# A change to a kernel

A Trainium2 kernel in Tile. Each change is traced through the code before it is run; then its result is given, and at the end why.

## The inputs

From the reference program:

~~~python
kernel_name = 'mk_seq_preln_d4_jaxref_r8_f404c4'
~~~

The reference program's inputs, by name, type and shape:

~~~text
L0_attn_x: float32 [8, 512, 128]
L0_attn_Wq: float32 [128, 128]
L0_attn_gq: float32 [128]
L0_attn_bq: float32 [128]
L0_attn_Wk: float32 [128, 128]
L0_attn_gk: float32 [128]
L0_attn_bk: float32 [128]
L0_attn_Wv: float32 [128, 128]
L0_attn_gv: float32 [128]
L0_attn_bv: float32 [128]
L0_attn_Wp: float32 [128, 128]
L0_attn_bp: float32 [128]
L0_ffn_Wm: float32 [128, 128]
L0_ffn_bm: float32 [128]
L0_ffn_expert_emb: float32 [16, 16]
L0_ffn_W1: float32 [16, 16, 64]
L0_ffn_b1: float32 [16, 64]
L0_ffn_W2: float32 [16, 64, 16]
L0_ffn_b2: float32 [16, 16]
L0_ffn_Wo: float32 [128, 128]
L0_ffn_bo: float32 [128]
L1_attn_w_qkv: float32 [384, 128]
L1_attn_w_out: float32 [128, 128]
L1_ffn_index_b: int32 [256]
L1_ffn_index_t: int32 [256]
L1_ffn_sw1: float32 [64, 128]
L1_ffn_sb1: float32 [64]
L1_ffn_sw2: float32 [64, 128]
L1_ffn_sb2: float32 [64]
L1_ffn_sw3: float32 [128, 64]
L1_ffn_sb3: float32 [128]
L1_ffn_s_ln_g: float32 [64]
L1_ffn_s_ln_b: float32 [64]
L1_ffn_sg_w: float32 [1, 128]
L1_ffn_sg_b: float32 [1]
L1_ffn_eg_w: float32 [8, 128]
L1_ffn_eg_b: float32 [8]
L1_ffn_exp_bias: float32 [8]
L1_ffn_ew1: float32 [8, 64, 128]
L1_ffn_eb1: float32 [8, 64]
L1_ffn_ew2: float32 [8, 64, 128]
L1_ffn_eb2: float32 [8, 64]
L1_ffn_ew3: float32 [8, 128, 64]
L1_ffn_eb3: float32 [8, 128]
L1_ffn_sel_ln_g: float32 [64]
L1_ffn_sel_ln_b: float32 [64]
L2_attn_q_w: float32 [16, 64, 128]
L2_attn_q_b: float32 [16, 1, 64]
L2_attn_k_w: float32 [16, 64, 128]
L2_attn_k_b: float32 [16, 1, 64]
L2_attn_v_w: float32 [16, 64, 128]
L2_attn_v_b: float32 [16, 1, 64]
L2_attn_l_w: float32 [128, 1024]
L2_attn_l_b: float32 [1, 128]
L2_ffn_expert_weights: float32 [1024, 2]
L2_ffn_expert_indices: int32 [1024, 2]
L2_ffn_w1_A: float32 [512, 128]
L2_ffn_w1_B: float32 [512, 512]
L2_ffn_w2_A: float32 [512, 512]
L2_ffn_w2_B: float32 [512, 128]
L3_attn_W1: float32 [128, 128]
L3_attn_W2: float32 [128, 128]
L3_attn_bias: float32 [128]
L3_attn_embeddings_table: float32 [21, 128]
L3_ffn_w_gate: float32 [352, 128]
L3_ffn_w_up: float32 [352, 128]
L3_ffn_w_down: float32 [128, 352]
~~~

## The kernel

This version passes the check below. Parts that the changes do not touch are left out, as marked.

~~~python
from types import SimpleNamespace
from contextlib import ExitStack, contextmanager
import numpy as np
import concourse.bacc as bacc
import concourse.bass as bass
import concourse.tile as tile
from concourse import mybir
from concourse.bass_utils import run_bass_kernel_spmd
F32 = mybir.dt.float32
I32 = mybir.dt.int32
U32 = mybir.dt.uint32
AF = mybir.ActivationFunctionType
ALU = mybir.AluOpType
AX = mybir.AxisListType
P = 128
D = 128
NB = 8
TB = 512
J = TB // P
NT = NB * J
# ... lines 21 to 41 left out
def _layout(w):
# ... lines 43 to 77 left out
    blobs["a2"] = {
# ... lines 79 to 85 left out
    blobs["f2"] = {
# ... lines 87 to 89 left out
        "w2b": _rows(w["L2_ffn_w2_B"]),
# ... lines 91 to 97 left out
    blobs["l3w"] = {
# ... lines 99 to 101 left out
        "down": w["L3_ffn_w_down"],
# ... lines 103 to 123 left out
        at, spans[blob] = 0, {}
# ... lines 125 to 129 left out
def body(ctx, tc, dram, spans, x_in, ib, it, ic, ei, out):
    nc = tc.nc
    const = ctx.enter_context(tc.tile_pool(name="const", bufs=1))
    resid = ctx.enter_context(tc.tile_pool(name="resid", bufs=1))
    stat = ctx.enter_context(tc.tile_pool(name="stat", bufs=3))
    norm = ctx.enter_context(tc.tile_pool(name="norm", bufs=2))
# ... lines 136 to 139 left out
            name="psum", bufs=1, space=bass.MemoryType.PSUM, reuse_waits="tile"
# ... lines 141 to 147 left out
    def bank(tag="one"):
        if tag == "one" and "own" in banks:
            return banks["own"]
        return banks["pool"].tile([P, TB], F32, tag=tag, name="ps1", bufs=banks["tags"][tag])
# ... lines 152 to 154 left out
        rows, cols = dram[blob].shape
# ... lines 156 to 158 left out
    x = [resid.tile([P, J, D], F32, tag=f"x{b}", name=f"x{b}") for b in range(NB)]
    c = load("c", nc.scalar)
    c.update(load("ce", nc.scalar, first))
    for b in range(NB):
# ... lines 163 to 180 left out
    f2, a2 = {}, {}
# ... lines 182 to 196 left out
    def mm(out_, lhs, rhs, start=True, stop=True):
        nc.tensor.matmul(out_, lhs, rhs, start=start, stop=stop)
    def by_token(terms, bias, width=D, tiles=J):
        ps = bank()
        pv = ps[:, : tiles * width].rearrange("p (j n) -> p j n", j=tiles)
        n = len(terms)
        for j in range(tiles):
            for i, (lhs, rhs) in enumerate(terms):
                last = bias is None and j == tiles - 1 and i == n - 1
                mm(pv[:, j, :], lhs(j), rhs, start=(j == 0 and i == 0), stop=last)
        if bias is not None:
            mm(pv, ones, bias.unsqueeze(1).to_broadcast([1, tiles, width]), start=False, stop=True)
        return pv
    def add_to_residual(b, pv):
        nc.vector.tensor_tensor(x[b], x[b], pv, ALU.add)
    def cols(t, j):
        return t[:, j * P : (j + 1) * P]
    def layer0():
        with ExitStack() as st:
# ... lines 216 to 220 left out
            h = once.tile([P, NB, TB], F32, tag="h", name="h")
            acc = once.tile([P, NB, TB], F32, tag="acc", name="acc")
            depth = once.tile([P, NB, TB], F32, tag="depth", name="depth")
            gates = [tc.dram_tile([P, TB], F32, name=f"gates{b}") for b in range(NB)]
# ... lines 225 to 227 left out
            l0 = [{} for _ in range(NB)]
# ... lines 229 to 259 left out
            def stats(b):
# ... lines 261 to 271 left out
            def turned(b):
                ps = bank()
                for j in range(J):
                    nc.tensor.transpose(cols(ps, j), l0[b]["xn"][:, j, :], ident)
                l0[b]["xt"] = norm.tile([P, TB], F32, tag="xt", name="xt")
                nc.scalar.copy(l0[b]["xt"], ps)
            def project(b):
                for k, name in enumerate(("wv", "wq", "wk")):
                    ps = bank()
                    mm(ps, a0[name], l0[b]["xt"])
# ... lines 282 to 303 left out
            def turn_v(b):
                ps = bank()
# ... lines 306 to 309 left out
            def gram(b):
                vt = l0[b]["vt"]
                ps = bank()
                for j in range(J):
                    mm(ps[:, :P], cols(vt, j), cols(vt, j), start=(j == 0), stop=(j == J - 1))
# ... lines 315 to 318 left out
            def gram_out(b):
                ps = bank()
                mm(ps[:, :P], l0[b]["vv"], a0["wp"])
                l0[b]["m"] = ap.tile([P, P], F32, tag="m", name="m")
                nc.vector.tensor_copy(l0[b]["m"], ps[:, :P])
            def attended(b):
                m = l0[b]["m"]
                add_to_residual(b, by_token([(lambda j: cols(hs[1][:, b, :], j), m)], None))
            def hidden(b):
                ps = bank()
                mm(ps, f0["wm"], l0[b]["xt"])
                nc.scalar.activation(h[:, b, :], ps, AF.Identity, bias=f0["bm"])
            def logits(b):
                ps = bank()
                for j in range(J):
                    mm(cols(ps, j), h[:, b, j * P : (j + 1) * P], emb_f)
# ... lines 335 to 340 left out
            def choice(b):
# ... lines 342 to 370 left out
                ps = bank()
# ... lines 372 to 388 left out
            ):
                hs = [hp.tile([P, NB, TB], F32, tag=f"h{k}", name=f"h{k}") for k in range(3)]
                bst = [hp.tile([P, NB, 6], F32, tag=f"bst{k}", name=f"bst{k}") for k in range(3)]
                def run(stages, iterations):
                    for i in iterations:
                        for f, lag in stages:
                            if 0 <= i + lag < NB:
                                f(i + lag)
                run(
                    (
                        (scale, 2),
                        (stats, 3),
# ... lines 401 to 404 left out
                    range(-3, NB + 2),
# ... lines 406 to 408 left out
                run(
                    (
# ... lines 411 to 415 left out
                        (stats, 0),
# ... lines 417 to 423 left out
                        (lambda b: keep_clock(6), -3 - NB // 2),
                    ),
                    range(-4, NB + 3),
# ... lines 427 to 431 left out
            wp = st.enter_context(tc.tile_pool(name="f0", bufs=2))
# ... lines 433 to 441 left out
            def first_half(b, e):
                hm = wp.tile([P, 4, TB], F32, tag="hm", name="hm", bufs=3)
                p1, p3 = bank("first"), threes[e % 2]
                for i in (1, 2, 3, 0):
                    r = slice(32 * i, 32 * (i + 1))
                    mm(
# ... lines 448 to 455 left out
            def second_half(b, e, hm, gs):
                po = bank()
                for i in range(4):
                    mm(
# ... lines 460 to 467 left out
                if (b, e) == (NB - 1, 15):
                    l0[b]["last"] = pr
                elif e > 0:
                    nc.gpsimd.tensor_tensor(acc[:, b, :], acc[:, b, :], pr, ALU.add)
            def finish(b):
                terms = [(lambda j: acc[:, b, j * P : (j + 1) * P], f0["wo"])]
                if "last" in l0[b]:
                    terms.append((lambda j: cols(l0[b]["last"], j), f0["wo"]))
                add_to_residual(b, by_token(terms, None))
            def places():
                for name, src, n, dst in (("fb", idx_bc, 256, at_row), ("fc", idx_col, 2, at_col)):
# ... lines 479 to 481 left out
                    for k, size in ((0, NB), (1, TB)):
# ... lines 483 to 512 left out
            units = [(b, e) for b in range(NB) for e in range(16)]
            with tc.manual_schedule():
                gs = {}
                choices = [(choice(b), 16 * (b - 1) - 5) for b in range(1, NB)]
# ... lines 517 to 531 left out
                def fetch(done):
                    k = len(gs)
                    if k < 4 * NB and k // 4 in written and (k < 3 or 4 * (k - 2) <= done):
# ... lines 535 to 557 left out
                finish(NB - 1)
# ... lines 559 to 582 left out
    def scaled(dst, src, by, n, j0=0):
# ... lines 584 to 592 left out
    t = [{} for _ in range(NB)]
    def stats(b):
# ... lines 595 to 599 left out
    def turned(pool, tag, src, bufs=2):
        ps = bank()
# ... lines 602 to 606 left out
    def turn_(b):
        t[b]["xt"] = turned(norm, "xt", t[b]["xn"])
    def first_norms():
        stats(0)
        yield "V"
        stats(1)
# ... lines 613 to 626 left out
    def keep_clock(n):
        ps = bank()
        for _ in range(n):
            mm(cols(ps, 0), ident, ident)
# ... lines 631 to 638 left out
    def layer1():
        with tc.tile_pool(name="l1", bufs=2) as wp, tc.tile_pool(name="l1c", bufs=1) as once:
# ... lines 641 to 647 left out
            def project_q(b):
                pq = bank()
                mm(pq, l1["wqkv"][:, :P], t[b]["xt"])
                t[b]["eq"] = exponential("q", pq, [P, TB])
# ... lines 652 to 656 left out
            def project_kv(b):
                pk = bank2()
                pkv = pk.rearrange("p a (j n) -> p (a j) n", j=2)
                for j in range(J):
                    mm(pkv[:, j, :], cols(t[b]["xt"], j), l1["wqkv"][:, P:])
# ... lines 662 to 669 left out
            def gather(b):
                ps = bank()
                for j in range(J):
                    mm(
# ... lines 674 to 684 left out
            def attend(b):
                po = bank2()
                for j in range(J):
                    mm(
# ... lines 689 to 706 left out
            def turn_o(b):
                ps = bank()
# ... lines 709 to 712 left out
            def output(b):
                ot = t[b]["ot"]
                add_to_residual(b, by_token([(lambda j: cols(ot, j), l1["wout"])], None))
# ... lines 716 to 725 left out
            def gated(z, pv, n):
                s = wp.tile([P, J, 64], F32, tag="s", name="s")
                nc.scalar.activation(s[:, :n, :], pv[:, :, :64], AF.Tanh, scale=0.5)
                def rest_of_it():
                    nc.vector.scalar_tensor_tensor(
                        s[:, :n, :], s[:, :n, :], 1.0, pv[:, :, :64], ALU.add, ALU.mult
                    )
                    nc.vector.scalar_tensor_tensor(
                        z, s[:, :n, :], 0.5, pv[:, :, 64:], ALU.mult, ALU.mult
                    )
                return rest_of_it
            def f_product(b):
# ... lines 738 to 740 left out
                t[b]["gated"] = gated(t[b]["z"], pv, J)
            def f_gate(b):
                f_product(b)
                t[b]["gated"]()
# ... lines 745 to 749 left out
            def z_turned(zn, i, n):
                ps = bank()
# ... lines 752 to 777 left out
            def chosen_biases():
                c_["two"] = [bank2(), bank2()]
                for m in range(2):
                    for k, name in enumerate(("eb1", "eb2")):
                        mm(c_["two"][m][:, k, :], ones, rows[name], stop=False)
# ... lines 783 to 788 left out
            def chosen_products():
                xm = once.tile([P, 256], F32, tag="xm", name="xm")
                ps = bank()
# ... lines 792 to 794 left out
                ps = bank()
                g9 = ps[:, :18].rearrange("p (m e) -> p m e", m=2)
                for m in range(2):
                    mm(g9[:, m, :], cols(xm, m), l1["gates"], start=(m == 0), stop=False)
                mm(
# ... lines 800 to 806 left out
                for m in range(2):
                    two = c_["two"][m]
                    mm(two[:, 0, :], cols(xm, m), l1["ew1"], start=False)
                    mm(two[:, 1, :], cols(xm, m), l1["ew2"], start=False)
# ... lines 811 to 815 left out
                c_["gated"] = gated(c_["zs"][:, 2:, :], pz, 2)
# ... lines 817 to 820 left out
                c_["one"] = one = once.tile(wide, F32, tag="one", name="one")
# ... lines 822 to 829 left out
                    at = wp.tile([P, 8], U32, tag="at", name="at")
# ... lines 831 to 841 left out
            def chosen_shared():
                c_["gated"]()
# ... lines 844 to 855 left out
            def chosen_mix():
# ... lines 857 to 865 left out
                pp = bank()
# ... lines 867 to 882 left out
            def chosen_turn():
# ... lines 884 to 886 left out
                for m in range(2):
# ... lines 888 to 894 left out
                    pt = bank()
# ... lines 896 to 900 left out
                    pts.append(zte)
            def chosen_out():
# ... lines 903 to 908 left out
                po = bank()
                for m in range(2):
                    pom = po[:, m * D : (m + 1) * D]
                    for i in range(4):
                        mm(
# ... lines 914 to 919 left out
                    mm(
# ... lines 921 to 931 left out
            stages = (
# ... lines 933 to 938 left out
                (stats, 2),
# ... lines 940 to 953 left out
            with tc.manual_schedule():
# ... lines 955 to 959 left out
                for i in range(NB):
                    for f, lag in stages:
                        if 0 <= i + lag < NB and (f, i) != (turn_, 0):
# ... lines 963 to 1008 left out
                t[6]["gated"]()
# ... lines 1010 to 1015 left out
                t[7]["gated"]()
# ... lines 1017 to 1034 left out
                t[0]["next"] = turned(norm, "xt", xn)
# ... lines 1036 to 1048 left out
    def fp4_scale(pool, src, blocks, bufs=1):
# ... lines 1050 to 1078 left out
    def late_weights(wp):
        for name in ("gate", "up", "down"):
            n = I3 if name == "down" else 3 * D
# ... lines 1082 to 1088 left out
            ps = bank()
            if name == "down":
                for i, w in chunks:
                    nc.tensor.transpose(ps[:w, i * P : (i + 1) * P], wq[:, i * P : i * P + w], ident)
                wt["down"] = const.tile([P, 3, P], F32, tag="wd", name="wd")
                nc.vector.tensor_copy(
                    wt["down"][:, :2, :], ps[:, : 2 * P].rearrange("p (i n) -> p i n", i=2)
                )
                nc.vector.tensor_copy(wt["down"][:96, 2, :], ps[:96, 2 * P : 3 * P])
# ... lines 1098 to 1117 left out
        yield "P"
        pg = bank()
        nc.tensor.transpose(pg[:64, :P], gate.rearrange("p t e -> p (t e)"), ident)
        gt = norm.tile([P, J, D], F32, tag="xn", name="gt")[:64, 0, :]
        nc.vector.tensor_copy(gt, pg[:64, :P])
        for t in range(8):
            nc.sync.dma_start(
                gates2[:, t // J, (t % J) * P : (t % J + 1) * P], gt[8 * t : 8 * (t + 1), :]
            )
        yield "V"
    def late():
        with tc.tile_pool(name="a2", bufs=2) as wp, tc.tile_pool(name="l3", bufs=1) as lp:
            N = NB * 8
            qb = wp.tile([P, 8], F32, tag="qb", name="qb", bufs=1)
            xts, vs_, qks, exs, outs = {}, {}, {}, {}, {}
            steps = {}
            def at(frame, hook, *fs):
                steps.setdefault((frame, hook), []).extend(fs)
            def hook(frame, kind):
                for f in steps.pop((frame, kind), ()):
                    f()
            def norm_steps(b, dst, bias=None, part=(0, J)):
                t = {}
                tiles = range(*part)
                js = slice(*part)
                def stats():
                    s6 = stat.tile([P, J, 6], F32, tag="s6", name="s6")
                    t["mv"] = mv = stat.tile([P, J, 2], F32, tag="mv", name="mv")
                    t["rs"] = rs = stat.tile([P, J], F32, tag="rs", name="rs")
                    for j in tiles:
                        nc.vector.bn_stats(s6[:, j, :], x[b][:, j, :])
                    for j in tiles:
                        nc.vector.bn_aggr(mv[:, j, :], s6[:, j, :])
                    t["nb"] = nb = stat.tile([P, J], F32, tag="nb", name="nb")
                    nc.vector.tensor_scalar(nb[:, js], mv[:, js, 0], -1.0, None, ALU.mult)
                    rstd_(rs[:, js], mv[:, js, 1])
                    nc.gpsimd.tensor_tensor(nb[:, js], nb[:, js], rs[:, js], ALU.mult)
                def scale():
                    rs, nb = t["rs"], t["nb"]
                    t["xn"] = xn = norm.tile([P, J, D], F32, tag="xn", name="xn")
                    for j in tiles:
                        nc.scalar.activation(
                            xn[:, j, :],
                            x[b][:, j, :],
                            AF.Identity,
                            bias=nb[:, j : j + 1],
                            scale=rs[:, j : j + 1],
                        )
                    if bias is not None:
                        nc.gpsimd.tensor_tensor(
                            x[b][:, js, :],
                            x[b][:, js, :],
                            bc[bias].unsqueeze(1).to_broadcast([P, len(tiles), D]),
                            ALU.add,
                        )
                def turn_():
                    ps = bank()
                    for j in tiles:
                        nc.tensor.transpose(cols(ps, j), t["xn"][:, j, :], ident)
                    nc.scalar.copy(dst(), ps[:, part[0] * P : part[1] * P])
                return stats, scale, turn_, t
            def new_xt(b):
                def make():
                    xts[b] = wp.tile([P, TB], F32, tag="xt", name="xt")
                    return xts[b]
                return make
# ... lines 1184 to 1190 stand in the diff
                            pv[:, j, :],
                            cols(xts[b], j),
                            cols(a2["v"], cc),
                            start=(j == 0),
                            stop=(j == J - 1),
                        )
                    vs_[n] = v = wp.tile([P, J, P], F32, tag="v", name="v")
                    bias = cols(bc["vb"], cc).unsqueeze(1).to_broadcast([P, J, P])
                    nc.vector.tensor_tensor(v, pv, bias, ALU.add)
# ... lines 1200 to 1208 stand in the diff
                    nc.vector.tensor_scalar(k, pk, a2["kb"][:, cc : cc + 1], None, ALU.add)
                    qks[n] = q, k
            def scores(n, half, between):
                q, k = qks[n]
                if half == 0:
                    ex = {}
                    sm = wp.tile([P, J, 2], F32, tag="sm", name="sm")
                    vs = wp.tile([P, J, 2, 64], F32, tag="vs", name="vs")
                    exs[n] = ex, sm, vs
                ex, sm, vs = exs[n]
                tiles = (2 * half, 2 * half + 1)
                made = {}
                for kt in tiles:
                    ps = bank2()
                    for i in range(2):
                        r = slice(64 * i, 64 * (i + 1))
                        mm(ps[:, i, :], k[r, kt * P : (kt + 1) * P], q[r, :])
                    nm = wp.tile([P, 2], F32, tag="nm", name="nm", bufs=4)
                    nc.vector.tensor_reduce(nm, ps, AX.X, ALU.max, negate=True)
                    made[kt] = ps, nm
                for kt in tiles:
                    ps, nm = made[kt]
                    ex[kt] = wp.tile([P, 2, TB], F32, tag="ex", name="ex", bufs=7)
                    for i in range(2):
                        nc.scalar.activation(
                            ex[kt][:, i, :],
                            ps[:, i, :],
                            AF.Exp,
                            bias=nm[:, i : i + 1],
                            accum_out=sm[:, kt, i : i + 1],
                        )
                    if kt == tiles[0]:
                        between()
            def weigh(n, half):
                ex, sm, vs = exs[n]
                tiles = slice(2 * half, 2 * half + 2)
                nc.vector.reciprocal(sm[:, tiles, :], sm[:, tiles, :])
                nc.gpsimd.tensor_tensor(
                    vs[:, tiles, :, :],
                    vs_[n][:, tiles, :].rearrange("p j (i n) -> p j i n", i=2),
                    sm[:, tiles, :].unsqueeze(3).to_broadcast([P, 2, 2, 64]),
                    ALU.mult,
                )
            def context(n):
                ex, sm, vs = exs.pop(n)
                ps = bank("c")
                for kt in range(J):
                    for i in range(2):
                        mm(
                            ps[64 * i : 64 * (i + 1), :],
                            vs[:, kt, i, :],
                            ex[kt][:, i, :],
                            start=(kt == 0),
                            stop=(kt == J - 1),
                        )
                ct = wp.tile([P, TB], F32, tag="ct", name="ct")
                nc.scalar.copy(ct, ps)
                return ct
            def output(n, ct):
                b, cc = divmod(n, 8)
                if cc == 0:
                    outs[b] = bank("o")
                for j in range(J):
                    mm(
                        cols(outs[b], j),
                        cols(ct, j),
                        cols(a2["l"], cc),
                        start=(cc == 0 and j == 0),
                        stop=(cc == 7 and j == J - 1),
                    )
                if cc == 7 and n < N - 1:
                    add_to_residual(b, outs[b].rearrange("p (j d) -> p j d", j=J))
            w1b = f2["w1b"].rearrange("p (c f) -> p c f", c=4)
            w2a = f2["w2a"].rearrange("p (f e) -> p f e", f=4)
            ges = {}
            def fetch(b):
                ges[b] = lp.tile([P, 4, TB], F32, tag="ge", name="ge")
                for i in range(2):
                    nc.sync.dma_start(
                        ges[b][64 * i : 64 * (i + 1), :, :],
                        gates2.rearrange("(c i) b t -> i b c t", i=2)[i, b]
                        .unsqueeze(0)
                        .to_broadcast([64, 4, TB]),
                    )
            def experts(b, xt, meanwhile):
                cg = lp.tile([P, 4, TB], F32, tag="cg", name="cg")
                hms, pcs = {}, {}
                def low(cc):
                    pa = bank()
                    mm(pa, cols(f2["w1a"], cc), xt)
                    a = lp.tile([P, TB], F32, tag="lowa", name="lowa", bufs=2)
                    nc.vector.tensor_copy(a, pa)
                    return a
                def up(cc, a, fs):
                    for f in fs:
                        hms[cc, f] = wp.tile([P, 2, TB], F32, tag="ex", name="hm", bufs=7)
                        p1 = bank2()
                        for i in range(2):
                            r = slice(64 * i, 64 * (i + 1))
                            mm(p1[:, i, :], w1b[r, cc, f * P : (f + 1) * P], a[r, :])
                        nc.scalar.activation(hms[cc, f], p1, AF.Gelu)
                def down(cc, fs):
                    if fs[0] == 0:
                        pcs[cc] = bank("c")
                    for f in fs:
                        for i in range(2):
                            e = 2 * cc + i
                            mm(
                                pcs[cc][64 * i : 64 * (i + 1), :],
                                w2a[:, f, e * 64 : (e + 1) * 64],
                                hms[cc, f][:, i, :],
                                start=(f == 0),
                                stop=(f == 3),
                            )
                    if fs[-1] == 3:
                        nc.vector.tensor_tensor(cg[:, cc, :], pcs[cc], ges[b][:, cc, :], ALU.mult)
                a = low(0)
                for cc in range(5):
                    nxt = low(cc + 1) if cc < 3 else None
                    for fs in ((0, 1), (2, 3)):
                        if cc < 4:
                            up(cc, a, fs)
                        if cc == 0 and fs[0] == 0:
                            meanwhile()
# ... lines 1333 to 1351 stand in the diff
            def tap_weights():
                w = lp.tile([P, 4, TB], F32, tag="cg", name="tapw")
                for k, i in enumerate(turned_taps):
                    tap_w[i] = w[:, k // 4, (k % 4) * P : (k % 4 + 1) * P]
                    yield lambda i=i: nc.scalar.activation(
                        tap_w[i], l3["w2"], AF.Copy, scale=l3["taps"][:, i : i + 1]
                    )
            def shared3(b):
                t = {}
                def xp():
                    if "xp" not in t:
                        t["xp"] = lp.tile([P, pad + TB], F32, tag="xp", name="xp", bufs=2)
                        nc.gpsimd.memset(t["xp"][:, :pad], 0.0)
                    return t["xp"]
                def tile_(name, make):
                    if name not in t:
                        t[name] = make()
                    return t[name]
                return xp, tile_
            def layer3(b, xp, tile_, part=(0, J), conv_bank="one", h_tag="h"):
                t = {}
                j0, j1 = part
                lo, hi = j0 * P, j1 * P
                n = hi - lo
                whole = part == (0, J)
                pairs = range(j0 // 2, j1 // 2)
                def block(tag, bufs=1):
                    return lambda: lp.tile([P, TB], F32, tag=tag, name=tag, bufs=bufs)
                def tap(i):
                    return xp()[:, pad - i + lo : pad - i + hi], l3["taps"][:, i : i + 1]
                def conv_v(*taps):
                    acc = tile_("acc", block("acc", 2))[:, lo:hi]
                    for i in taps:
                        src, w = tap(i)
                        if "acc" in t:
                            nc.vector.scalar_tensor_tensor(acc, src, w, acc, ALU.mult, ALU.add)
                        else:
                            nc.vector.tensor_scalar(acc, src, w, None, ALU.mult)
                        t["acc"] = acc
                def conv_s(*taps):
                    for i in taps:
                        src, w = tap(i)
                        if "acs" not in t:
                            t["acs"] = p = tile_("acs", block("acs", 2))[:, lo:hi]
                            nc.scalar.activation(p, src, AF.Copy, scale=w)
                        else:
                            p = block("prod", 3)()[:, :n]
                            nc.scalar.activation(p, src, AF.Copy, scale=w)
                            nc.gpsimd.tensor_tensor(t["acs"], t["acs"], p, ALU.add)
                def conv_p(*taps):
                    t["conv"] = ps = bank(conv_bank)
                    for j in range(j0, j1):
                        for i in (0, *taps):
                            mm(
                                cols(ps, j),
                                xp()[:, pad - i + j * P : pad - i + (j + 1) * P],
                                tap_w[i] if i else l3["w1"],
                                start=(j == j0 and i == 0),
                                stop=False,
                            )
                def join():
                    nc.vector.tensor_tensor(t["acc"], t["acc"], t["acs"], ALU.add)
                def added(ps):
                    nc.vector.tensor_tensor(
                        x[b][:, j0:j1, :],
                        x[b][:, j0:j1, :],
                        ps[:, lo:hi].rearrange("p (j d) -> p j d", d=D),
                        ALU.add,
                    )
                def conv_out():
                    if "conv" not in t:
                        conv_p()
                    for j in range(j0, j1):
                        mm(
# ... lines 1426 to 1432 left out
                def quant_x1():
                    src = t2["xn"][:, j0:j1, :].rearrange("p j d -> p (j d)")
                    t["fx"] = fp4_scale(lp, src, n // 16, 1 if whole else 2)
                def quant_x2():
                    t["xq"] = t["fx"][1].rearrange("p n k -> p (n k)")
                    fp4_round(lp, t["xq"], *t["fx"], n // 16)
                def turn_x():
                    ps = bank()
                    for j in range(j1 - j0):
                        nc.tensor.transpose(cols(ps, j), cols(t["xq"], j), ident)
                    t["xt"] = xt = tile_("xt", block("xt3", 2))[:, lo:hi]
                    nc.scalar.copy(xt, ps[:, :n])
# ... lines 1445 to 1449 left out
                    return flat[:, : J * I3].rearrange("p (j i) -> p j i", j=J)
                def gated(j):
                    h = tile_("h", h_tile)
                    if whole:
                        pg, pu = bank(), bank()
                    else:
                        two = bank2()
                        pg, pu = two[:, 0, :], two[:, 1, :]
                    mm(pg[:, :I3], cols(t["xt"], j - j0), wt["gate"])
                    mm(pu[:, :I3], cols(t["xt"], j - j0), wt["up"])
                    s = lp.tile([P, I3], F32, tag="s", name="s", bufs=2)
                    nc.scalar.activation(s, pg[:, :I3], AF.Tanh, scale=0.5)
                    def rest():
                        nc.vector.scalar_tensor_tensor(s, s, 1.0, pg[:, :I3], ALU.add, ALU.mult)
                        nc.vector.scalar_tensor_tensor(
                            h[:, j, :], s, 0.5, pu[:, :I3], ALU.mult, ALU.mult
                        )
                    t["rest", j] = rest
                def gated_v(j):
                    t.pop(("rest", j))()
                def pair(i):
                    h = tile_("h", h_tile)
                    return h[:, 2 * i : 2 * i + 2, :].rearrange("p j i -> p (j i)")
                def quant_h1(i):
                    t["fh", i] = fp4_scale(lp, pair(i), 44)
                def quant_h2(i):
                    fp4_round(lp, pair(i), *t["fh", i], 44)
                def quant_h2_tile(i, j):
                    sc, a = t["fh", i]
                    k = slice(22 * j, 22 * (j + 1))
                    h = tile_("h", h_tile)
                    fp4_round(lp, h[:, 2 * i + j, :], sc[:, k], a[:, k, :], 22)
                def turn_h(i):
                    h = tile_("h", h_tile)
                    ht = tile_("ht", lambda: lp.tile([P, J, 3, P], F32, tag="ht", name="ht"))
                    for j in (2 * i, 2 * i + 1):
                        pt = bank()
                        for k, w in chunks:
                            nc.tensor.transpose(
                                pt[:w, k * P : (k + 1) * P], h[:, j, k * P : k * P + w], ident
                            )
                        nc.scalar.copy(
                            ht[:, j, :2, :], pt[:, : 2 * P].rearrange("p (i n) -> p i n", i=2)
                        )
                        nc.scalar.copy(ht[:96, j, 2, :], pt[:96, 2 * P : 3 * P])
                def down():
                    ht = tile_("ht", None)
                    po = bank()
                    for j in range(j0, j1):
                        for k, w in chunks:
                            mm(
                                cols(po, j),
                                ht[:w, j, k, :],
                                wt["down"][:w, k, :],
                                start=(j == j0 and k == 0),
                                stop=(j == j1 - 1 and k == 2),
                            )
                    added(po)
                    nc.sync.dma_start(
                        out[b * TB + lo : b * TB + hi, :].rearrange("(j p) d -> p j d", p=P),
                        x[b][:, j0:j1, :],
                    )
                stats, scale, turn_, _ = norm_steps(
                    b, lambda: xp()[:, pad + lo : pad + hi], "b3", part
                )
                stats2, scale2, _, t2 = norm_steps(b, None, None, part)
# ... lines 1516 to 1558 stand in the diff
            start = [8 * b + (9 if b < 2 else 8) for b in range(NB)]
            experts_after = {}
            for b in range(2):
                made = {}
                def make(made=made):
                    made["xt"] = lp.tile([P, TB], F32, tag="xt3", name="xt3", bufs=2)
                    return made["xt"]
                stats, scale, turn_, _ = norm_steps(b, make)
                at(8 * b + 9, "V", stats)
                at(8 * b + 9, "G", scale)
                at(8 * b + 9, "E", turn_)
                experts_after[8 * b + 9] = (b, made)
            for b in range(NB - 1):
                last = planned(b, start[b])
            weights = []
            at(24, "G", lambda: weights.extend(tap_weights()))
            for k in range(len(turned_taps)):
                at(25 + k, "G", lambda: weights.pop(0)())
            def end():
                xp, tile_ = shared3(NB - 1)
                A, B = (
                    layer3(NB - 1, xp, tile_, (2 * i, 2 * i + 2), "co"[i], "ge") for i in range(2)
                )
                L = last
                f = start[NB - 2]
                for key in [k for k in steps if k[0] >= f + 8]:
                    del steps[key]
                ct = context(N - 1)
                output(N - 1, ct)
                for h in (A, B):
                    h.added(outs[NB - 1])
                    h.stats()
                L.gated(0)
                A.scale()
                L.gated_v(0)
                A.turn_()
                L.gated(1)
                B.scale()
                L.gated_v(1)
                B.turn_()
                L.gated(2)
                A.conv_p(*turned_taps)
                A.conv_v(*range(13, 17))
                A.conv_s(*range(17, 21))
                L.gated_v(2)
                L.gated(3)
                B.conv_p(*turned_taps)
                L.quant_h1(0)
                B.conv_v(*range(13, 17))
                B.conv_s(*range(17, 21))
                A.join()
                A.conv_out()
                A.stats2()
                L.gated_v(3)
                L.quant_h2(0)
                B.join()
                A.scale2()
                B.conv_out()
                B.stats2()
                A.quant_x1()
                A.quant_x2()
                L.turn_h(0)
                B.scale2()
                L.quant_h1(1)
                A.turn_x()
                A.gated(0)
                A.gated(1)
                B.quant_x1()
                B.quant_x2()
                A.gated_v(0)
                A.gated_v(1)
                B.turn_x()
                L.quant_h2(1)
                A.quant_h1(0)
                B.gated(2)
                B.gated(3)
                B.gated_v(2)
                A.quant_h2(0)
                L.turn_h(1)
                B.gated_v(3)
                L.down()
                B.quant_h1(1)
                A.turn_h(0)
                B.quant_h2_tile(1, 0)
                B.quant_h2_tile(1, 1)
                A.down()
                B.turn_h(1)
                B.down()
            def rows_in(b):
                made = {}
                def make():
                    made["put"] = put_rows(b, lp, nc.vector, "cg")
                def product():
                    scaled_add(b, put_product(made["put"]), inv)
                return make, product
            for b in range(1, NB):
                make, product = rows_in(b)
                at(b - 1, "V", make)
                at(b - 1, "E", product)
            with tc.manual_schedule():
                nc.vector.tensor_scalar(qb, a2["qb"], 0.125, None, ALU.mult)
                fetch(0)
                xts[0] = t[0]["next"]
# ... lines 1662 to 1673 stand in the diff
                    weigh(n, 1)
                    hook(n, "E")
# ... lines 1676 to 1682 stand in the diff
    with tc.manual_schedule():
        layer0()
        later = ctx.enter_context(tc.tile_pool(name="later", bufs=1, side="right"))
        f2.update(load("f2", nc.sync, later))
        a2.update(load("a2", nc.sync, later))
        with psum({"two": 2, "one": 4}):
            layer1()
        early.close()
        with psum({"two": 2, "c": 1, "o": 1, "one": 2}):
            late()
def build(inputs):
    w = {k: np.asarray(v) for k, v in inputs.items()}
    arrays, spans = _joined(_layout(w))
    arrays["x"] = np.ascontiguousarray(w["L0_attn_x"].reshape(NT * P, D))
    arrays["ib"] = np.ascontiguousarray(w["L1_ffn_index_b"].reshape(1, 256))
    arrays["it"] = np.ascontiguousarray(w["L1_ffn_index_t"].reshape(1, 256))
    by_row = np.stack([w["L1_ffn_index_b"], w["L1_ffn_index_t"]]).reshape(2, 2, P)
    arrays["ic"] = np.ascontiguousarray(by_row.transpose(2, 0, 1))
    arrays["ei"] = np.ascontiguousarray(
        w["L2_ffn_expert_indices"].reshape(8, P, 2).transpose(1, 0, 2)
    )
    nc = bacc.Bacc("TRN2", target_bir_lowering=False, num_devices=1)
    dram = {
        k: nc.dram_tensor(f"in_{k}", a.shape, mybir.dt.from_np(a.dtype), kind="ExternalInput").ap()
        for k, a in arrays.items()
    }
    out = nc.dram_tensor("out", (NT * P, D), F32, kind="ExternalOutput").ap()
    with tile.TileContext(nc) as tc, ExitStack() as ctx:
        body(ctx, tc, dram, spans, dram["x"], dram["ib"], dram["it"], dram["ic"], dram["ei"], out)
    return nc, {f"in_{k}": a for k, a in arrays.items()}
def kernel(**inputs):
    nc, arrays = build(inputs)
    r = run_bass_kernel_spmd(nc, [arrays], core_ids=[0])
    return r.results[0]["out"].reshape(NB, TB, D)
~~~

## The check

Each version is built for the chip and then run in the instruction-level simulator with its race detector on. The run must end, and the outputs must be finite and agree with the reference within bounds. A version can fail by a data race, a semaphore race, a deadlock, NaN or inf, wrong values, a read of memory that it has not written, or a refusal by the build. The simulator fills memory that was never written with NaN and refuses most reads of bytes that still belong to an earlier tile. Tile gives a tile its slot at its first write; tiles of one tag take their slots in the order in which the code first writes them, while other ready work may be reordered; a deadlock over slots is found when the kernel is built.

## Change 1, to the kernel above

~~~diff
--- before.py
+++ after.py
@@ -1184,7 +1184,7 @@
             def values(n):
                 if n < N:
                     b, cc = divmod(n, 8)
-                    ps = bank()
+                    ps = bank("c")
                     pv = ps.rearrange("p (j n) -> p j n", j=J)
                     for j in range(J):
                         mm(
@@ -1200,9 +1200,9 @@
             def queries(n):
                 if n < N:
                     b, cc = divmod(n, 8)
-                    pq, pk = bank(), bank()
+                    pk, pq = bank(), bank()
+                    mm(pk, cols(a2["k"], cc), xts[b])
                     mm(pq, cols(a2["q"], cc), xts[b])
-                    mm(pk, cols(a2["k"], cc), xts[b])
                     q = wp.tile([P, TB], F32, tag="q", name="q", bufs=3)
                     k = wp.tile([P, TB], F32, tag="k", name="k", bufs=3)
                     nc.scalar.activation(q, pq, AF.Identity, bias=qb[:, cc : cc + 1], scale=0.125)
@@ -1333,19 +1333,21 @@
                         if cc > 0:
                             down(cc - 1, fs)
                     a = nxt
-                ps = bank()
-                for j in range(J):
-                    for i in range(4):
-                        mm(
-                            cols(ps, j),
-                            cols(cg[:, i, :], j),
-                            cols(f2["w2b"], i),
-                            start=(j == 0 and i == 0),
-                            stop=(j == J - 1 and i == 3),
-                        )
-                add_to_residual(b, ps.rearrange("p (j d) -> p j d", j=J))
                 if b == 0:
                     fetch(1)
+                def last():
+                    ps = bank()
+                    for j in range(J):
+                        for i in range(4):
+                            mm(
+                                cols(ps, j),
+                                cols(cg[:, i, :], j),
+                                cols(f2["w2b"], i),
+                                start=(j == 0 and i == 0),
+                                stop=(j == J - 1 and i == 3),
+                            )
+                    add_to_residual(b, ps.rearrange("p (j d) -> p j d", j=J))
+                return last
             pad = 20
             turned_taps = tuple(range(1, 13))
             tap_w = {}
@@ -1516,43 +1518,44 @@
                 return SimpleNamespace(**{k: v for k, v in locals().items() if callable(v)})
             def planned(b, f0_):
                 s = layer3(b, *shared3(b))
-                late_x = 7 if b == NB - 2 else 8
+                soon = b < 2 or b == NB - 2
+                z = 9 - soon
                 plan = [
-                    (1, "V", s.stats),
+                    (1, "V", s.stats) if b < 2 else (0, "E", s.stats),
                     (1, "G", s.scale),
                     (1, "E", s.turn_),
                     (2, "V", lambda: s.conv_v(1, 2, 3, 4)),
                     (2, "G", lambda: s.conv_s(6, 7)),
                     (2, "E", lambda: s.conv_s(8, 9, 10)),
-                    (3, "V", lambda: s.conv_v(5)),
+                    (2, "E", lambda: s.conv_v(5)),
                     (3, "G", lambda: s.conv_s(11, 12)),
                     (3, "E", lambda: s.conv_s(13, 14, 15)),
                     (4, "G", lambda: s.conv_s(16, 17)),
                     (4, "E", lambda: s.conv_s(18, 19, 20)),
                     (5, "V", s.join),
                     (5, "E", s.conv_out),
-                    (6, "V", s.stats2),
+                    (5, "E", s.stats2),
                     (6, "G", s.scale2),
-                    (7, "V", s.quant_x1),
-                    (late_x, "V", s.quant_x2),
-                    (late_x, "E", s.turn_x),
-                    (11, "V", lambda: s.quant_h1(0)),
-                    (12, "V", lambda: s.quant_h2(0)),
-                    (13, "V", lambda: s.quant_h1(1)),
-                    (14, "V", lambda: s.quant_h2(1)),
-                    (14, "P", lambda: s.turn_h(0)),
-                    (15, "P", lambda: s.turn_h(1)),
-                    (15, "E", s.down),
+                    (6, "E", s.quant_x1) if soon else (7, "V", s.quant_x1),
+                    (z - 1, "V", s.quant_x2),
+                    (z - 1, "E", s.turn_x),
+                    (z + 2, "V", lambda: s.quant_h1(0)),
+                    (z + 3, "V", lambda: s.quant_h2(0)),
+                    (z + 4, "V", lambda: s.quant_h1(1)),
+                    (z + 5, "V", lambda: s.quant_h2(1)),
+                    (z + 5, "P", lambda: s.turn_h(0)),
+                    (z + 6, "P", lambda: s.turn_h(1)),
+                    (z + 6, "E", s.down),
                 ]
                 for j in range(J):
-                    plan.append((9 + j, "P", lambda j=j: s.gated(j)))
-                    plan.append((9 + j, "V", lambda j=j: s.gated_v(j)))
+                    plan.append((z + j, "P", lambda j=j: s.gated(j)))
+                    plan.append((z + j, "V", lambda j=j: s.gated_v(j)))
                 for frame, kind, f in plan:
                     at(f0_ + frame, kind, f)
                 return s
             for b in range(1, NB):
                 stats, scale, turn_, _ = norm_steps(b, new_xt(b), "lb")
-                n = max(8 * b - 9, 3)
+                n = max(8 * b - 10, 3)
                 at(n, "V", stats)
                 at(n + 1, "G", scale)
                 at(n + 1, "E", turn_)
@@ -1662,12 +1665,15 @@
                 queries(0)
                 for n in range(N):
                     scores(n, 0, lambda: (n > 0 or (values(0), queries(1)), hook(n, "P")))
+                    if n - 1 in experts_after:
+                        waiting()
                     hook(n, "V")
                     if n - 1 in exs:
                         ct = context(n - 1)
                     weigh(n, 0)
                     hook(n, "G")
-                    scores(n, 1, lambda: queries(n + 2))
+                    scores(n, 1, lambda: None)
+                    queries(n + 2)
                     if n > 0:
                         output(n - 1, ct)
                     values(n + 1)
@@ -1676,7 +1682,7 @@
                     if n in experts_after:
                         eb, made = experts_after[n]
                         kept = []
-                        experts(eb, made["xt"], lambda: kept.append(context(n)))
+                        waiting = experts(eb, made["xt"], lambda: kept.append(context(n)))
                         ct = kept[0]
                 end()
             assert not steps, steps
~~~

### Trace

1. The diff, in order.
- `values`: its PSUM tile moves from tag "one" to tag "c".
- `queries`: `pk` is taken and written before `pq`, both tag "one".
- `experts`: the closing product (a "one" bank, reading `cg`) and the residual add become the returned closure `last`; `fetch(1)` now precedes it.
- `planned`: frames move. `soon = b < 2 or b == NB - 2`, `z = 9 - soon`; `stats`, `stats2`, `conv_v(5)`, `quant_*`, `turn_x`, `gated`, `gated_v`, `turn_h` and `down` shift.
- The "lb" norms start at `max(8 * b - 10, 3)`.
- Main loop: `waiting()` is called after `scores(n, 0, ...)` in the frame after an experts frame; `queries(n + 2)` follows `scores(n, 1, ...)`; `waiting` is bound by `experts`.

2. PSUM in this phase is `psum({"two": 2, "c": 1, "o": 1, "one": 2})`, which is 2·2+1+1+2 = 8 banks if a "two" tile spans two, as its `ps[:, i, :]` of TB floats indicates. The Trainium skill's PSUM page gives 8 banks of 2 KiB per partition, so nothing is spare. Tag "c" has one slot and "one" has two.

3. Does `values` on "c" meet another open "c" tile? `context(n - 1)` fills its bank and copies it with `nc.scalar.copy(ct, ps)` before returning. `values(n + 1)` comes later in the frame and ends with its DVE add into `v`. In `experts`, `meanwhile()` runs `context(n)` at cc=0 before the first `down`. `pcs[cc]` is then open from `down(cc, (0, 1))` to the multiply after `down(cc, (2, 3))`, and only `up` and `low` lie between, on "two" and "one". The tenants are disjoint.

4. `queries`: both banks are read in the same call, `pq` by the activation and `pk` by the `tensor_scalar`. With `bufs=3`, q and k of n+2 take the slot of n-1, whose scores ended one frame earlier. The swap only changes slot order and the order of the two products on PE.

5. xts: `xts[b]` is written at frame 8b-9 hook "E" for b≥2. The "xt" tag of `wp` was used without a bufs argument, so 2 slots, and xts[b-2] must be finished. Its last n is 8b-9: `values(8b-9)` runs in frame 8b-10. For b=3 that is frame 14, against a write in frame 15. Its first reader, `queries(8b)`, runs in frame 8b-2. Closed by these numbers.

6. Residual order. For b≥2, f0 is 8b+8 and `s.stats` is at (0,"E"), frame 8b+8; `output(8b+7, ct)` with its add runs earlier in that frame. For b=0, f0=9 and `s.stats` is at frame 10 "V"; `waiting()` stands before `hook(n, "V")`, so the experts' add precedes it. For b=1 the frame is 18, in the same way.

7. `cg`: written in frames 9 and 17, read by `waiting()` in 10 and 18. `put_rows(..., "cg")` runs in frames 0 to 6 and `tapw` begins in frame 24 or later. `fetch(1)` refills tag "ge" (one slot) after the last multiply by `ges[0]`. `waiting` is bound in frame 9 before its first call in 10. All closed.

8. `end()`: f = start[6] = 56, and keys of frame 64 and above are deleted. For b=6, z=8: `quant_x1` is at 62, `quant_x2` and `turn_x` at 63, `gated(0)` at 64 and deleted, as `end` expects when it calls `L.gated(0)`. For b=5, f0=48 and z=9, so `down` is at 63 "E". The closing assert on `steps` finds nothing left.

9. Stat tiles with 3 slots: for a middle block, `stats` to `scale` spans residues 0E to 1G, `stats2` to `scale2` 5E to 6G, and the "lb" norm 6V to 7G. At most two are live. The "xn" of `scale2` is passed to `quant_x1` by 7V, before the "lb" norm's scale at 7G.

10. Now `waiting()` against the "one" slots. Which "P" hooks run just before it? `scores(n, 0, between)` calls `between()` after its first kt, and that runs `hook(n, "P")`. Frame 10: the first P entry is block 0's `gated(0)` at 9+8 = 17, so frame 10 has none. `last` takes a free "one" slot there and finishes.

11. Frame 18: block 0 has f0=9 and `soon` true, so z=8. `plan.append((z + j, "P", ...gated(j)))` puts `gated(0..3)` at 17, 18, 19, 20, and `gated_v(j)` in the same frames under "V". Thus `hook(18, "P")` runs `gated(1)`. The part is the default, `whole` is true, and `pg, pu = bank(), bank()` fills both "one" slots. `rest`, the last reader of `pg` and `pu`, is only stored in `t["rest", j]`.

12. Next comes `if n - 1 in experts_after: waiting()`. Since 17 = 8·1+9 is a key, `last` of block 1 runs: `ps = bank()` asks for a third "one" tile, then 16 matmuls, then `add_to_residual` on DVE. Only afterwards does `hook(n, "V")` call `gated_v(1)`, whose two `scalar_tensor_tensor` read `pg` and `pu`.

13. Can another slot be had? `bank` returns `banks["own"]` only if that key exists; the `psum` helper is left out, but the call for `late` names no such tag. The preceding frame's banks are irrelevant: `pg` and `pu` are the two newest tenants. `last` must take the older slot, `pg`, whose release includes the first `rest` instruction.

14. Can `rest` move ahead of the blocked add? The code runs inside `tc.manual_schedule()`, whose name and hand-placed hooks imply code order per engine. Then DVE holds the residual add before `rest`; the add needs `last`'s matmuls on PE; those need `pg` free; `pg` needs `rest`. The Trainium skill's PSUM page calls the VectorE queue strict FIFO, so `rest` cannot overtake at run time. Before the change, block 0's first `gated` was at 9+9 = 18 and the experts' product finished inside frame 17, so the product's tile did not meet this interval.

15. Frames 17, 19 and 20 have no `waiting()` between P and V. `turn_h` of block 0 is at 22 and 23, clear of `gated`.

16. Forecast: the slot cycle in frame 18 is the one fault found, and it holds on every schedule that keeps code order. It should appear as a deadlock when the kernel is built. The remaining doubt is whether the scheduler may lift `gated_v(1)` above the blocked add.

Verdict before the run: it deadlocks (chance of passing: 8 in 100).

### Result

The version deadlocked.

~~~text
DeadlockException: Deadlock detected!
Tile ps1_7392 (needed by I-7393, InstMatmult from kernel.py::198) is waiting for a slot of tag 'one' of pool 'psum' (bufs=2); all of that tag's slots are held by ps1_7383, ps1_7384.
If the tiles on a line above must be live at the same time, raise bufs= for their tag or give some of them another tag.
  line 1720, in kernel: nc, arrays = build(inputs)
  line 1716, in build: with tile.TileContext(nc) as tc, ExitStack() as ctx:
~~~

## Trying a fix

Steps 11 to 14 found this fault: `ps1_7383` and `ps1_7384` are `pg` and `pu` of `gated(1)`, `ps1_7392` is the third "one" tile, taken by `last` in frame 18, and I-7393 its first matmul, issued through `mm` at line 198. A repair must run `waiting()` before `hook(n, "P")` and `s.stats`.

~~~diff
--- before.py
+++ after.py
@@ -1665,7 +1665,12 @@
                 queries(0)
                 for n in range(N):
-                    scores(n, 0, lambda: (n > 0 or (values(0), queries(1)), hook(n, "P")))
-                    if n - 1 in experts_after:
-                        waiting()
+                    def between():
+                        if n == 0:
+                            values(0)
+                            queries(1)
+                        if n - 1 in experts_after:
+                            waiting()
+                        hook(n, "P")
+                    scores(n, 0, between)
                     hook(n, "V")
                     if n - 1 in exs:
~~~

In frame 18 `last` takes a "one" slot whose earlier reader already stands ahead of it in code order, and its residual add precedes `gated(1)` and `hook(n, "V")`. So `gated` waits on nothing later, and `stats` still sees the sum. The slot count is unchanged; the scores' two "two" tiles are separate. The remaining risk is a fault in the shifted frames that the build stopped short of, chiefly in left-out helpers. Chance of passing: 86 in 100.

The patched version passed the check.

The run confirms that the early call cures the slot cycle and that the shifted frames pass together; no run tested a hunk alone, and the version was not run on a chip. Given up is the product's place behind the second tile's exponentials and the "P" hook. "A repair must run `waiting()` before `hook(n, "P")`" is too strong: only the add must precede `s.stats`, and a free slot of another tag would do.

## Why change 1 failed

The rule that decides the case is the check's: a tile gets its slot at its first write, and tiles of one tag are first written in code order. A tile whose slot can be freed only by a reader that must itself wait behind one of the tile's own users can never start. Here the stored `rest` was that reader, and the residual add stood ahead of it on the same engine.

Before the change the product ran inside `experts` and was finished in frame 17, while block 0's `gated` began at 9 + 9 = 18. The hunk that defers the product makes the fault: it puts `last` between `hook(18, "P")` and `hook(18, "V")`. Moving `gated` one frame earlier only decides whose tiles are open there. By the code, with the old frames they would be those of `gated(0)`, and the cycle would be the same.

On a chip. The build stops while the instructions are being ordered, so no program exists and nothing reaches a chip.

The trace in hindsight. One detail of step 3 is wrong, without effect: between the two `down` calls that fill one `pcs` only `up` stands, since `low` runs before the inner loop over `fs`. Steps 11 to 14 decided the case, and they hold.

Step 14 took code order per engine from the name `manual_schedule`, which was a guess; the deadlock bears it out and closes the doubt left in step 16. Step 13 rested on the left-out `psum` helper; the message's bufs=2 confirms the count. The trace named no second fault, and the patched version's pass shows none.

To carry over. When a computation is split into a deferred call, list which tiles of its PSUM tag are open at the new call site, including those whose readers are stored closures run at a later hook, and compare that count, plus the tiles of the tag that the call itself holds at once, with the tag's `bufs`. Do it for the frame numbers as the same change leaves them.
